# A change to a kernel

A Trainium2 kernel in raw Bass. Each change is traced through the code before it is run; then its result is given, and at the end why.

## The inputs

From the reference program:

~~~python
kernel_name = 'mk_hybrid_d1_jaxref_r8_d0d799'
~~~

The reference program's inputs, by name, type and shape:

~~~text
L0_attn_a_x: float32 [4, 512, 256]
L0_attn_a_Wq_sem: float32 [128, 256]
L0_attn_a_Wk_sem: float32 [128, 256]
L0_attn_a_Wq_geo: float32 [128, 256]
L0_attn_a_Wk_geo: float32 [128, 256]
L0_attn_a_Wv: float32 [256, 256]
L0_attn_a_Wo: float32 [256, 256]
L0_attn_b_Wqg: float32 [256, 3072]
L0_attn_b_Wkv: float32 [256, 3072]
L0_attn_b_Wo: float32 [2048, 256]
L0_attn_b_ls_iaw: float32 [16]
L0_attn_b_ls_hws: float32 [16]
L0_ffn_w1: float32 [704, 256]
L0_ffn_w2: float32 [704, 256]
L0_ffn_w3: float32 [256, 704]
~~~

## The kernel

This version passes the check below. Parts that the changes do not touch are left out, as marked.

~~~python
from contextlib import ExitStack
import concourse.bass as bass
from concourse import mybir
F32 = mybir.dt.float32
F32R = mybir.dt.float32r
BF16 = mybir.dt.bfloat16
F16 = mybir.dt.float16
ALU = mybir.AluOpType
ACT = mybir.ActivationFunctionType
AX = mybir.AxisListType
P = 128
B, S, DM = 4, 512, 256
TOK = B * S
NT = TOK // P
TB = S // P
KD = DM // P
H = 16
DH = 16
NG = B * H // 4
# ... lines 20 to 29 left out
def at(start, n):
    return slice(start, start + n) if isinstance(start, int) else bass.ds(start, n)
def known(v):
    return isinstance(v, int)
# ... lines 34 to 39 left out
def ffn_batches(first, u, batch, loop):
    batch(first, 0, u, ln=u + 1)
    if first:
        with loop(1, B - 1) as b:
            batch(first + b, b, u + b, ln=u + b + 1)
        batch(first + B - 1, B - 1, u + B - 1)
# ... lines 46 to 49 left out
def program(nc, x, consts, wqk, wv, wo_a, w12, w3, wb, wo_b, ls, out, stop=9):
# ... lines 51 to 54 left out
    with ctx:
# ... lines 56 to 60 left out
        xT_hi = sb("xT_hi", [P, KD, TOK], F32R)
        xT_lo = sb("xT_lo", [P, KD, TOK], F32R)
# ... lines 63 to 70 left out
        ident, mask32, sel, ones = (cst[:, i, :] for i in range(4))
# ... lines 72 to 79 left out
        xn = sb("xn", [P, TB, DM])
        ident_h = sb("ident_h", [P, P], F16)
        ls_sb = sb("ls_sb", [P, 2, H])
        head = sb("head", [P, 4, H])
# ... lines 84 to 118 left out
        wob = sb("wob", [P, H, DM])
        wb_raw = sb("wb_raw", [P, KD, HW])
        wob_hi = sb("wob_hi", [P, H, DM], F32R)
        wob_lo = sb("wob_lo", [P, H, DM], F32R)
        bias = sb("bias", [P, TB])
        sq = sb("sq", [P, TB, 2 * DV])
        ss = sb("ss", [P, 3 * TB])
        rs = sb("rs", [P, 3 * TB])
        sa2 = sb("sa2", [P, TB])
        ra = sb("ra", [P, TB])
        qk = sb("qk", [P, TB, 2, DK])
        qk16 = sb("qk16", [P, TB, 6, DK], F16)
        kqT = [sb(f"kqT{i}", [P, 2, S], F16) for i in range(2)]
        qlT = [sb(f"qlT{i}", [P, S], F16) for i in range(2)]
        vn = [sb(f"vn{i}", [P, TB, DV]) for i in range(2)]
        relu = sb("relu", [P, 2, S])
        attn = sb("attn", [P, TB, S])
        silu = sb("silu", [P, S])
        gate = [sb(f"gate{i}", [P, S]) for i in range(2)]
        agg2 = sb("agg2", [P, S])
        gated = sb("gated", [P, S])
        gated_hi = sb("gated_hi", [P, S], F32R)
        gated_lo = sb("gated_lo", [P, S], F32R)
        norm = sb("norm", [P, 3, TB])
        fsig = sb("fsig", [P, 2, S])
# ... lines 144 to 149 stand in the diff
            "const_in", "trig_in", "wqk_in", "wv_in", "woa_in", "ffn_in"))
        x_in = [sem(f"x_in{b}") for b in range(B)]
        half_set, bf_const, wa_hi, wa_lo = (sem(n) for n in ("half_set", "bf_const", "wa_hi", "wa_lo"))
        as_done, as_tot, tot_out, thr_set, below_set, wq_set = (sem(n) for n in (
            "as_done", "as_tot", "tot_out", "thr_set", "below_set", "wq_set"))
        ln_stats, ln_mv, ln_eps, ln_rstd, ln_nmr, ln_xn, ln_tp, ln_hi, ln_lo = (sem(n) for n in (
            "ln_stats", "ln_mv", "ln_eps", "ln_rstd", "ln_nmr", "ln_xn", "ln_tp", "ln_hi", "ln_lo"))
        pj_mm, pj_sem, pj_t, pj_rot, pj_p1, pj_r1, pj_p2, pj_p3, v_mm, v_out = (sem(n) for n in (
            "pj_mm", "pj_sem", "pj_t", "pj_rot", "pj_p1", "pj_r1", "pj_p2", "pj_p3", "v_mm", "v_out"))
        pj_out = [sem(f"pj_out{i}") for i in range(2)]
        ks_ones, vg_pad, vg_set, stack_in = (sem(n) for n in ("ks_ones", "vg_pad", "vg_set", "stack_in"))
        p1_mm, p1_red, m_split, m_tr, m_copied, m_out, m_in = (sem(n) for n in (
            "p1_mm", "p1_red", "m_split", "m_tr", "m_copied", "m_out", "m_in"))
        p2_mm, p2_exp, pv_mm, ot_copied, den_mm, den_out, den_in, den_inv, inv_out, inv_in, inv_mm, rwide_set, ao_set, oa_mm, x_a = (sem(n) for n in (
            "p2_mm", "p2_exp", "pv_mm", "ot_copied", "den_mm", "den_out", "den_in", "den_inv", "inv_out", "inv_in", "inv_mm", "rwide_set", "ao_set", "oa_mm", "x_a"))
        y_out = sem("y_out")
        m3_zero = sem("m3_zero")
        up_mm, sig_set, hid_set, hi_set, lo_set, dn_mm, x_f = (sem(n) for n in (
            "up_mm", "sig_set", "hid_set", "hi_set", "lo_set", "dn_mm", "x_f"))
        wob_in, wob_high, wob_low, wb_in, ls_in, ra_set, ls_exp, r_set, wb_hi, wb_lo = (sem(n) for n in (
            "wob_in", "wob_high", "wob_low", "wb_in", "ls_in", "ra_set", "ls_exp", "r_set", "wb_hi", "wb_lo"))
# ... lines 171 to 174 left out
        sim_mm, relu_set, attn_set, av_mm, agg2_set, gated_set, ghi_set, glo_set, ssum_mm, ssum_out = (sem(n) for n in (
            "sim_mm", "relu_set", "attn_set", "av_mm", "agg2_set", "gated_set", "ghi_set", "glo_set", "ssum_mm", "ssum_out"))
        red_set0, bias_set = sem("kq_red_set"), sem("bias_set")
        norm_set, tanh_set, factor_set, ob_mm, x_b = (sem(n) for n in (
            "norm_set", "tanh_set", "factor_set", "ob_mm", "x_b"))
# ... lines 180 to 184 left out
        LN_BANKS = [5, 6]
# ... lines 186 to 189 left out
        def _(sp):
# ... lines 191 to 217 left out
            def load_stack(k):
# ... lines 219 to 224 left out
                for s, dst, which in ((0, qs, (0, 0, 1, 0, 2, 1)), (1, ks, (0, 1, 0, 2, 0, 1))):
                    for slot, a in enumerate(which):
                        src = scratch[s, a].rearrange("(r h) t -> r h t", h=H)
                        sp.dma_start(dst[slot * DH:(slot + 1) * DH, at(slot_at, 1), :, :].rearrange("p r g t -> p (r g) t"),
                                     src[:, at(head_at, 4), at(token_at, S)]).then_inc(stack_in, 16)
            def move_max(k):
# ... lines 231 to 233 left out
                for a in range(MROWS):
                    if a == 1 and (not known(k) or k >= 1):
                        sp.wait_ge(m_in, read)
                    sp.dma_start(mscratch[at(half_at, 1), a, :].rearrange("o (r c) -> (o r) c", c=P),
                                 mT[a * 16:(a + 1) * 16, :]).then_inc(m_out, 16)
                sp.wait_ge(m_out, written)
                sp.dma_start(qs[KROWS:KROWS + MROWS, at(slot_at, 1), :, :].rearrange("p r g t -> p (r g t)"),
                             mscratch[at(half_at, 1), :, :].rearrange("o a n -> (o a) n")).then_inc(m_in, 16)
# ... lines 242 to 253 left out
            with sp.Fori(1, NG - 3) as k:
# ... lines 255 to 261 left out
            def load_head(h):
                if not known(h) or h:
                    sp.wait_ge(wb_lo, h)
                sp.dma_start(wb_raw[:, :, :], wb[:, at(h, 1), :].rearrange("(k p) o c -> p k (o c)", p=P)).then_inc(wb_in, 16)
            if stop >= 3:
                load_head(0)
                with sp.Fori(1, H) as h:
# ... lines 269 to 273 left out
            elif stop == 3:
                sp.wait_ge(x_b, 2 * B * H)
# ... lines 276 to 284 left out
        def _(pool):
# ... lines 286 to 292 left out
            def ln_rstd_of(u):
                pool.wait_ge(ln_mv, TB * (u + 1))
                pool.tensor_tensor(lnw[:, 0, :], mv[:, :, 1], eps[:, :], ALU.add).then_inc(ln_eps, 1)
                pool.wait_ge(ln_eps, u + 1)
                pool.tensor_tensor(lnw[:, 1, :], lnw[:, 0, :], neghalf[:, 0:TB], ALU.pow).then_inc(ln_rstd, 1)
            pool.wait_ge(half_set, 2)
            for u in range(B):
                ln_rstd_of(u)
# ... lines 301 to 313 left out
            def fill_vg(k, i):
                if not known(k) or k >= 2:
                    pool.wait_ge(pv_mm, k - 1)
                pool.tensor_copy(vg[i][:, :, :, 0:DH],
                                 v_all[:, at(k, 1), :, :].rearrange("p o j (g d) -> p (o j) g d", g=4)).then_inc(vg_set, 1)
            fill_vg(0, 0)
            fill_vg(1, 1)
            with pool.Fori(1, NG // 2) as j:
                fill_vg(2 * j, 0)
                fill_vg(2 * j + 1, 1)
            def low_weights(h):
                two = at(h, 2)
                pool.wait_ge(wob_high, 4)
                pool.tensor_tensor(wob_lo[:, two, :], wob[:, two, :], wob_hi[:, two, :].bitcast(F32), ALU.subtract).then_inc(wob_low, 1)
            ln_rstd_of(B)
            with pool.Fori(B + 1, 3 * B) as u:
                ln_rstd_of(u)
                low_weights(2 * (u - B - 1))
            low_weights(H - 2)
            if stop >= 3:
                def inverse_norms(v):
                    pool.wait_ge(ss_set, v + 1)
                    if not known(v) or v >= 1:
                        pool.wait_ge(vn_set, v)
                    pool.tensor_tensor(rs[:, :], ss[:, :], neghalf[:, 0:3 * TB], ALU.pow).then_inc(rs_set, 1)
                def inverse_aggregate(v):
                    pool.wait_ge(ssum_out, v + 1)
                    if not known(v) or v >= 1:
                        pool.wait_ge(factor_set, v)
                    pool.tensor_tensor(ra[:, :], sa2[:, :], neghalf[:, 0:TB], ALU.pow).then_inc(ra_set, 1)
                def gated_low(v):
                    pool.wait_ge(ghi_set, v + 1)
                    if not known(v) or v >= 1:
                        pool.wait_ge(ob_mm, 2 * v)
                    pool.tensor_tensor(gated_lo[:, :], gated[:, :], gated_hi[:, :].bitcast(F32), ALU.subtract).then_inc(glo_set, 1)
                inverse_norms(0)
                inverse_norms(1)
                gated_low(0)
                inverse_aggregate(0)
                inverse_norms(2)
                with pool.Fori(2, B * H - 1) as u:
                    gated_low(u - 1)
# ... lines 356 to 365 stand in the diff
            act.preload_act_table(ACT.Exp)
            act.wait_ge(const_in, 16)
            act.activation(ident_b[:, :], ident, ACT.Copy).then_inc(bf_const, 1)
            act.activation(mask_b[:, :], mask32, ACT.Copy).then_inc(bf_const, 1)
            act.activation(ident_h[:, :], ident, ACT.Copy).then_inc(bf_const, 1)
            act.wait_ge(wqk_in, 16)
            act.activation(big_hi[:, :], wqk_raw, ACT.Copy).then_inc(wa_hi, 1)
            act.wait_ge(wv_in, 16)
            act.activation(wv_hi[:, :, :].rearrange("p k c -> p (k c)"), wv_raw, ACT.Copy).then_inc(wa_hi, 1)
# ... lines 375 to 381 stand in the diff
            for b in range(B - 1):
                ln_high(b, b)
            act.wait_ge(ffn_in, 3 * 16)
            sum_weights(0)
            sum_weights(1)
            ln_high(B - 1, B - 1)
            sum_weights(2)
            def parts_act(b):
                for s in range(2):
                    n = 2 * b + s
                    act.wait_ge(pj_mm, 3 * n + 1)
                    if not known(b) or b >= 1:
                        act.wait_ge(pj_p3, n - 1)
                    act.activation(rot[:, s, 0], bank[2 + 3 * s][:, :], ACT.Copy).then_inc(pj_sem, 1)
                    act.wait_ge(pj_rot, n + 1)
                    act.wait_ge(pj_sem, n + 1)
                    if not known(b) or b >= 1:
                        act.wait_ge(pj_out[s], b * 3 * 16)
                    act.activation(parts[:, s, 0], rot[:, s], ACT.Copy).then_inc(pj_p1, 1)
                    act.wait_ge(pj_r1, n + 1)
                    act.activation(parts[:, s, 1], rot[:, s], ACT.Copy).then_inc(pj_p2, 1)
            parts_act(0)
            act.wait_ge(as_tot, 1)
            act.activation(total[:, :], bank[1][:, 0:3], ACT.Copy).then_inc(tot_out, 1)
            with act.Fori(1, B) as b:
                parts_act(b)
            def values_out(tiles):
                for t in tiles:
                    act.wait_ge(v_mm, t + 1)
                    act.activation(v_all[:, t // TB * 4:t // TB * 4 + 4, t % TB, :],
                                   bank[V_BANKS[t % 2]][:, 0:DM].rearrange("p (g c) -> p g c", g=4), ACT.Copy).then_inc(v_out, 1)
            def ot_out(k, i):
# ... lines 414 to 416 left out
                act.activation(OTs[:, i], bank[5][:, :], ACT.Copy).then_inc(ot_copied, 1)
# ... lines 418 to 425 left out
            def max_out(k):
# ... lines 427 to 429 left out
                act.activation(mT[:, :], bank[7].bitcast(BF16)[0:MROWS * 16, 0:P], ACT.Copy).then_inc(m_copied, 1)
# ... lines 431 to 444 left out
            def act_group(k, i, between=None):
# ... lines 446 to 449 left out
                if between:
                    between()
# ... lines 452 to 463 left out
            with act.Fori(2, NG // 2 - 1) as j:
# ... lines 465 to 472 left out
            def ffn_high(f, n):
                act.wait_ge(hid_set, n + 1)
                if not known(n) or n >= 3:
                    act.wait_ge(dn_mm, n - 2)
                act.activation(big_hi[:, (f % 3) * S:(f % 3 + 1) * S], hid[:, f % 2], ACT.Copy).then_inc(hi_set, 1)
            def ffn_act(v, b, own, ln=None, last=None):
                for f in range(NF):
                    n = NF * v + f
                    act.wait_ge(up_mm, 2 * n + 1)
                    if not known(n) or n >= 2:
                        act.wait_ge(hid_set, n - 1)
                    act.activation(fsig[:, f % 2], bank[f % 2][:, :], ACT.Sigmoid).then_inc(sig_set, 1)
                    if f or not known(b) or b:
                        ffn_high((f - 1) % NF, n - 1)
                    if known(v) and v == 0 and f >= 2:
                        four = slice(4 * (f - 2), 4 * (f - 1))
                        act.wait_ge(wob_in, 16)
                        act.activation(wob_hi[:, four, :], wob[:, four, :], ACT.Copy).then_inc(wob_high, 1)
                    if ln is not None and f == 3:
                        ln_high(ln, b + 1)
                    if last is not None and f == 5:
                        ln_high(last, b - 1)
# ... lines 495 to 507 stand in the diff
                    act.wait_ge(sim_mm, n + 1)
                    if not known(n) or n >= 2:
                        act.wait_ge(attn_set, n - 1)
                    act.activation(relu[:, j % 2], bank[3 + j % 2], ACT.Relu, bias=bias[:, b:b + 1]).then_inc(relu_set, 1)
                if prv:
                    act.wait_ge(av_mm, u)
                    if not known(u) or u >= 2:
                        act.wait_ge(ssum_mm, u - 1)
                    act.activation(agg2[:, :], bank[5], ACT.Square).then_inc(agg2_set, 1)
                    act.wait_ge(gated_set, u)
                    if not known(u) or u >= 2:
                        act.wait_ge(ob_mm, 2 * (u - 1))
                    act.activation(gated_hi[:, :], gated[:, :], ACT.Copy).then_inc(ghi_set, 1)
                if nxt:
                    act.wait_ge(kqv_mm, u + 2)
                    if not known(u) or u >= 0:
                        act.wait_ge(red_set, u + 1)
                    act.activation(sq[:, :, :].rearrange("p t c -> p (t c)"), psum[:, 0:1024], ACT.Square).then_inc(sq_set, 1)
                if cur:
                    act.wait_ge(tr_mm, u + 1)
                    if not known(u) or u >= 2:
                        act.wait_ge(sim_mm, 4 * (u - 1))
                    act.activation(kqT[p][:, :, :].rearrange("p a t -> p (a t)"), bank[7].bitcast(F16), ACT.Copy).then_inc(tr_out, 1)
                    act.wait_ge(trl_mm, u + 1)
                    act.activation(qlT[p][:, :], bank[4].bitcast(F16)[:, 0:S], ACT.Copy).then_inc(trl_out, 1)
                if prv:
                    act.wait_ge(norm_set, u)
                    act.activation(norm[:, 1, :], norm[:, 0, :], ACT.Tanh).then_inc(tanh_set, 1)
                if nxt:
                    act.wait_ge(gate_mm, u + 2)
                    act.activation(silu[:, :], bank[2], ACT.Silu).then_inc(silu_set, 1)
                if cur:
# ... lines 540 to 542 left out
                if nxt:
# ... lines 544 to 547 left out
                if split:
                    head_high(h + 1)
                if cur:
                    scores_relu(2)
                    scores_relu(3)
                if between:
                    between()
                if nxt:
                    act.wait_ge(qk_set, u + 2)
                    if not known(u) or u >= 0:
                        act.wait_ge(trl_mm, u + 1)
                    act.activation(qk16[:, :, 0:4:2, :], qk[:, :, :, :], ACT.Copy).then_inc(q_hi, 1)
            def head_high(h):
                act.wait_ge(wb_in, 16 * (h + 1))
                if not known(h) or h >= 1:
                    act.wait_ge(gate_mm, B * h)
                act.activation(big_hi[:, 0:KD * HW], wb_raw[:, :, :].rearrange("p k c -> p (k c)"),
                               ACT.Copy).then_inc(wb_hi, 1)
            if stop >= 3:
                act.wait_ge(r_set, 3)
                act.wait_ge(dn_mm, NF * B)
                head_high(0)
                act.preload_act_table(ACT.Silu)
                att_act(-1, 3, True, False, False, False, between=lambda: ln_high(3 * B - 1, B - 1))
                for b in range(B):
                    att_act(0, b, True, True, b > 0, b == 2)
                with act.Fori(1, H - 1) as h:
# ... lines 575 to 584 stand in the diff
            dve.memset(m3[:, :], 0.0).then_inc(m3_zero, 1)
            def ln_stat(u, b):
                for t in range(TB):
                    dve.bn_stats(stats[:, t, :], xres[:, at(b * TB + t, 1), :].rearrange("p o c -> p (o c)")).then_inc(ln_stats, 1)
                dve.wait_ge(ln_stats, TB * (u + 1))
                if not known(u):
                    dve.memset(hold[:, :], 0.0)
                for t in range(TB):
                    dve.bn_aggr(mv[:, t, :], stats[:, t, :]).then_inc(ln_mv, 1)
            def ln_norm(u, b):
                dve.wait_ge(ln_rstd, u + 1)
                dve.scalar_tensor_tensor(lnw[:, 2, :], mv[:, :, 0], -1.0, lnw[:, 1, :], ALU.mult, ALU.mult).then_inc(ln_nmr, 1)
                dve.wait_ge(ln_nmr, u + 1)
                if not known(u) or u >= 1:
                    dve.wait_ge(ln_tp, 2 * u)
                for t in range(TB):
                    dve.tensor_scalar(xn[:, t, :], xres[:, at(b * TB + t, 1), :].rearrange("p o c -> p (o c)"),
                                      lnw[:, 1, t:t + 1], lnw[:, 2, t:t + 1], ALU.mult, ALU.add).then_inc(ln_xn, 1)
# ... lines 603 to 609 stand in the diff
                dve.tensor_tensor(big_lo[:, :], wqk_raw, big_hi[:, :].bitcast(F32), ALU.subtract).then_inc(wa_lo, 1)
                dve.wait_ge(wa_hi, 2)
                dve.tensor_tensor(wv_lo[:, :, :].rearrange("p k c -> p (k c)"), wv_raw,
                                  wv_hi[:, :, :].rearrange("p k c -> p (k c)").bitcast(F32), ALU.subtract).then_inc(wa_lo, 1)
            dve.wait_ge(x_in[0], 16)
            ln_stat(0, 0)
            for b in range(B):
                ln_norm(b, b)
                if b < B - 1:
                    dve.wait_ge(x_in[b + 1], 16)
                    ln_stat(b + 1, b + 1)
                if b == 0:
                    weights_low()
                ln_low(b, b)
            dve.wait_ge(trig_in, 16)
            def third_part(n, s):
                dve.wait_ge(pj_p2, n + 1)
                dve.tensor_tensor(parts[:, s, 2], rot[:, s], parts[:, s, 1], ALU.subtract).then_inc(pj_p3, 1)
            def rope_and_parts(b):
                for s in range(2):
                    n = 2 * b + s
# ... lines 631 to 647 left out
            with dve.Fori(2, B) as b:
# ... lines 649 to 688 left out
            def add_out(k, r):
# ... lines 690 to 692 left out
                rows = xres[:, at((k // 4) * TB + 2 * r, 2), :]
# ... lines 694 to 719 left out
            with dve.Fori(2, NG // 2 - 1) as j:
                dve_group(2 * j, 0)
                dve_group(2 * j + 1, 1)
            dve_group(NG - 2, NG % 2)
            ln_stat(B, 0)
            dve_group(NG - 1, (NG - 1) % 2)
            ln_norm(B, 0)
            invert_wide(NG - 2)
            dve_group(NG, NG % 2)
            normalise(NG - 2, NG % 2)
            invert_wide(NG - 1)
            ln_low(B, 0)
            add_out(NG - 2, 0)
            add_out(NG - 2, 1)
            normalise(NG - 1, (NG - 1) % 2)
            def ffn_low(f, n):
                dve.wait_ge(hi_set, n + 1)
                dve.tensor_tensor(big_lo[:, (f % 3) * S:(f % 3 + 1) * S], hid[:, f % 2],
                                  big_hi[:, (f % 3) * S:(f % 3 + 1) * S].bitcast(F32), ALU.subtract).then_inc(lo_set, 1)
            def ffn_add(v, b):
                dve.wait_ge(dn_mm, NF * (v + 1))
                for r in range(2):
# ... lines 742 to 747 stand in the diff
                    n = NF * v + f
                    dve.wait_ge(sig_set, n + 1)
                    dve.wait_ge(up_mm, 2 * n + 2)
                    if not known(n) or n >= 2:
                        dve.wait_ge(lo_set, n - 1)
# ... lines 753 to 758 stand in the diff
                        add_out(NG - 1, 0)
                        add_out(NG - 1, 1)
                        dve.wait_ge(x_a, 2 * NG)
                    if ln is not None and f == 2:
                        ln_norm(ln, b + 1)
                    if last is not None and f == 2:
                        dve.wait_ge(x_f, 2 * v)
                        dve.memset(hold[:, :], 0.0)
                        ln_stat(last, b - 1)
                    if ln is not None and f == 4:
                        ln_low(ln, b + 1)
                    if last is not None and f == 4:
                        ln_norm(last, b - 1)
                    if last is not None and f == 5:
                        ln_low(last, b - 1)
                if ln is None:
                    ffn_low(NF - 1, n)
                    ffn_add(v, b)
            dve.wait_ge(ls_exp, 2)
            dve.tensor_scalar(head[:, 0, :], head[:, 0, :], 1.0, None, ALU.add).then_inc(r_set, 1)
            dve.wait_ge(r_set, 1)
            dve.reciprocal(head[:, 1, :], head[:, 0, :]).then_inc(r_set, 1)
            dve.wait_ge(r_set, 2)
            dve.tensor_scalar(head[:, 2, :], head[:, 1, :], -1.0, 1.0, ALU.mult, ALU.add).then_inc(r_set, 1)
            dve.wait_ge(x_a, 2 * NG - 2)
            if stop >= 2:
                ffn_batches(0, B, ffn_dve, dve.Fori)
                dve.wait_ge(x_f, 2 * B)
            def head_low(h):
                dve.wait_ge(wb_hi, h + 1)
# ... lines 789 to 795 stand in the diff
                    dve.wait_ge(relu_set, TB * u + j + 1)
                    if j == 0 and past(1):
                        dve.wait_ge(av_mm, u)
                    dve.tensor_tensor(attn[:, j], relu[:, j % 2], relu[:, j % 2], ALU.mult).then_inc(attn_set, 1)
                def add_head(r):
                    dve.wait_ge(ob_mm, 2 * (u - 1) + r + 1)
                    for t in range(2):
                        row = xres[:, ((b - 1) % B) * TB + 2 * r + t, :]
                        last = dve.scalar_tensor_tensor(row, bank[6][:, t * DM:(t + 1) * DM], norm[:, 2, 2 * r + t:2 * r + t + 1],
                                                        row, ALU.mult, ALU.add)
# ... lines 806 to 812 stand in the diff
                        dve.wait_ge(glo_set, u - 1)
                    dve.tensor_tensor(gated[:, :], bank[5], gate[1 - p][:, :], ALU.mult).then_inc(gated_set, 1)
                if cur:
                    dve.wait_ge(q_hi, u + 1)
# ... lines 817 to 823 stand in the diff
                    dve.wait_ge(sq_set, u + 2)
                    if past(0):
                        dve.wait_ge(rs_set, u + 1)
                    dve.tensor_reduce(ss[:, 0:8].rearrange("p (t a) -> p t a", t=TB),
                                      sq[:, :, 0:2 * DK].rearrange("p t (a d) -> p t a d", a=2), AX.X, ALU.add).then_inc(red_set0, 1)
# ... lines 829 to 835 stand in the diff
                    dve.wait_ge(tanh_set, u)
                    dve.scalar_tensor_tensor(norm[:, 2, :], norm[:, 1, :], head[:, 3, at(hp, 1)], ra[:, :],
                                             ALU.mult, ALU.mult).then_inc(factor_set, 1)
                    dve.wait_ge(factor_set, u)
                    add_head(0)
                if cur:
                    square(0)
                    square(1)
                if between:
                    between()
                if nxt:
                    hn = h + (b + 1) // 4
                    dve.wait_ge(rs_set, u + 2)
                    inv_q = rs[:, 0:8].rearrange("p (t a) -> p t a", t=TB)[:, :, 1]
                    dve.tensor_scalar(inv_q, inv_q, head[:, 1, at(hn, 1)], None, ALU.mult).then_inc(rq_set, 1)
                    dve.wait_ge(rq_set, u + 2)
                    dve.tensor_tensor(qk[:, :, :, :], proj[:, :, 0:2 * DK].rearrange("p t (a d) -> p t a d", a=2),
                                      rs[:, 0:8].rearrange("p (t a o) -> p t a o", t=TB, o=1).broadcast_to([P, TB, 2, DK]),
                                      ALU.mult).then_inc(qk_set, 1)
                if cur:
                    square(2)
                if nxt:
                    dve.tensor_tensor(vn[1 - p][:, :, :], proj[:, :, 2 * DK:],
                                      rs[:, 8:12].rearrange("p (t o) -> p t o", o=1).broadcast_to([P, TB, DV]),
                                      ALU.mult).then_inc(vn_set, 1)
                if cur:
# ... lines 862 to 868 stand in the diff
                ln_stat(3 * B - 1, B - 1)
                ln_norm(3 * B - 1, B - 1)
                att_dve(-1, 3, True, False, False, False, between=lambda: ln_low(3 * B - 1, B - 1))
                for b in range(B):
                    att_dve(0, b, True, True, b > 0, b == 2)
# ... lines 874 to 886 stand in the diff
        def _(pe):
            def ln_transpose(u):
                for k in range(KD):
                    pe.wait_ge(ln_xn, TB * (u + 1))
# ... lines 891 to 897 stand in the diff
                if not known(b) or b >= 1:
                    pe.wait_ge(pj_rot, n - 1)
                    pe.wait_ge(pj_sem, n - 1)
                for m in range(3):
                    c = (3 * s + m) * P
                    for i, (w, xt) in enumerate(((big_hi, xT_hi), (big_hi, xT_lo), (big_lo, xT_hi))):
                        for k in range(KD):
                            last = pe.matmul(bank[2 + 3 * s + m][:, :], w[:, k * 768 + c:k * 768 + c + P],
                                             xt[:, k, at(b * S, S)], start=(i == 0 and k == 0), stop=(i == 2 and k == KD - 1))
                    last.then_inc(pj_mm, 1)
            pe.wait_ge(const_in, 16)
            for u in range(B - 1):
                ln_transpose(u)
            pe.wait_ge(wa_lo, 1)
            project_qk(0, 0)
            ln_transpose(B - 1)
            pe.wait_ge(ln_lo, B * KD)
            project_qk(0, 1)
            pe.wait_ge(as_done, 3)
            pe.matmul(bank[1][:, 0:3], ones, asum[:, :], start=True, stop=True).then_inc(as_tot, 1)
            with pe.Fori(1, B) as b:
                project_qk(b, 0)
                project_qk(b, 1)
            def project_v(t):
                if t >= 2:
                    pe.wait_ge(v_out, t - 1)
                for i, (xt, w) in enumerate(((xT_hi, wv_hi), (xT_hi, wv_lo), (xT_lo, wv_hi))):
# ... lines 925 to 933 left out
            def scores1(k, g):
                if g == 0:
                    pe.wait_ge(stack_in, (k + 1) * 12 * 16)
                r = at(k % 4, 1)
# ... lines 938 to 950 left out
            def scores2(k, g):
                if g == 0:
                    pe.wait_ge(m_in, (k + 1) * 16)
                r = at(k % 4, 1)
# ... lines 955 to 1005 left out
            def project_out(k, r):
# ... lines 1007 to 1009 left out
                for t in range(2):
                    last = pe.matmul(bank[OUT_BANKS[at_end(k)][r]][:, t * DM:(t + 1) * DM], values_of(k)[:, (2 * r + t) * P:(2 * r + t + 1) * P],
                                     woa[:, at(k % 4, 1), :].rearrange("p o c -> p (o c)"), start=True, stop=True)
# ... lines 1013 to 1039 left out
            with pe.Fori(2, NG // 2 - 1) as j:
# ... lines 1041 to 1047 left out
            ln_transpose(B)
            for r in range(2):
                project_out(NG - 2, r)
            def ffn_up(f, n, b):
                if not known(n) or n >= 2:
                    pe.wait_ge(hid_set, n - 1)
                for w in range(2):
                    for i, xt in enumerate((xT_hi, xT_lo)):
                        for k in range(KD):
                            last = pe.matmul(bank[2 * w + f % 2][:, :], w12q[:, w, k, f * P:(f + 1) * P], xt[:, k, at(b * S, S)],
                                             start=(i == 0 and k == 0), stop=(i == 1 and k == KD - 1))
                    last.then_inc(up_mm, 1)
            def ffn_down(f, n, v):
                pe.wait_ge(lo_set, n + 1)
                if f == 0 and known(v) and v == 0:
                    pe.wait_ge(x_a, 2 * NG)
                elif f == 0:
                    pe.wait_ge(x_f, 2 * v)
                for t in range(TB):
                    for i, part in enumerate((big_hi, big_lo)):
                        last = pe.matmul(bank[DOWN_BANKS[t // 2]][:, (t % 2) * DM:(t % 2 + 1) * DM],
                                         part[:, (f % 3) * S + t * P:(f % 3) * S + (t + 1) * P], w3q[:, f, :],
                                         start=(f == 0 and t % 2 == 0 and i == 0), stop=(f == NF - 1 and i == 1), skip_group_check=True)
                last.then_inc(dn_mm, 1)
            def ffn_pe(v, b, own, ln=None, last=None):
                pe.wait_ge(ln_lo, 2 * (own + 1))
                for f in range(NF):
                    n = NF * v + f
                    ffn_up(f, n, b)
# ... lines 1077 to 1082 stand in the diff
                        ffn_down(f - 2 + NF, n - 2, v - 1)
                    if ln is not None and f == 3:
                        ln_transpose(ln)
                    if last is not None and f == 5:
                        ln_transpose(last)
                if ln is None:
                    for f in range(NF - 2, NF):
                        ffn_down(f, NF * v + f, v)
            if stop >= 2:
# ... lines 1092 to 1098 stand in the diff
                def project_kqv():
                    if bn == 0:
                        pe.wait_ge(wb_lo, h + 2)
                    if past(0):
                        pe.wait_ge(vn_set, u + 1)
                    for t in range(TB):
                        tok = slice(bn * S + t * P, bn * S + (t + 1) * P)
                        for i, (xt, w) in enumerate(((xT_hi, big_hi), (xT_hi, big_lo), (xT_lo, big_hi))):
                            for k in range(KD):
                                last = pe.matmul(psum[:, t * 2 * DV:(t + 1) * 2 * DV], xt[:, k, tok], w[:, k * HW:k * HW + 2 * DV],
                                                 start=(i == 0 and k == 0), stop=(i == 2 and k == KD - 1))
                    last.then_inc(kqv_mm, 1)
                def project_gate():
                    if past(0):
                        pe.wait_ge(silu_set, u + 1)
                    for i, (w, xt) in enumerate(((big_hi, xT_hi), (big_lo, xT_hi), (big_hi, xT_lo))):
                        for k in range(KD):
                            last = pe.matmul(bank[2], w[:, k * HW + 2 * DV:(k + 1) * HW], xt[:, k, bn * S:(bn + 1) * S],
                                             start=(i == 0 and k == 0), stop=(i == 2 and k == KD - 1))
                    last.then_inc(gate_mm, 1)
                def transpose_kq():
# ... lines 1120 to 1133 left out
                def similarities(j):
                    n = TB * u + j
                    if j == 0:
                        pe.wait_ge(tr_out, u + 1)
                        pe.wait_ge(trl_out, u + 1)
                        if past(1):
                            pe.wait_ge(ssum_out, u)
# ... lines 1141 to 1149 left out
                        if past(1):
                            pe.wait_ge(gated_set, u)
                    last = pe.matmul(bank[5], vn[p][:, j, :], attn[:, j], start=(j == 0), stop=(j == TB - 1))
                    if j == TB - 1:
                        last.then_inc(av_mm, 1)
                def sum_squares():
                    pe.wait_ge(agg2_set, u)
                    pe.wait_ge(relu_set, TB * u - 1)
                    for t in range(TB):
                        last = pe.matmul(bank[3][:, t:t + 1], agg2[:, t * P:(t + 1) * P], ones[:, 0:1], start=True, stop=True)
                    last.then_inc(ssum_mm, 1)
                def project(r):
                    hp = h - (1 if b == 0 else 0)
                    pe.wait_ge(glo_set, u)
                    if r == 1 or past(2):
                        pe.wait_ge(x_b, 2 * (u - 1) + r)
                    for t in range(2):
                        for i, (g, w) in enumerate(((gated_hi, wob_hi), (gated_hi, wob_lo), (gated_lo, wob_hi))):
                            last = pe.matmul(bank[6][:, t * DM:(t + 1) * DM], g[:, (2 * r + t) * P:(2 * r + t + 1) * P],
                                             w[:, at(hp, 1), :].rearrange("p o c -> p (o c)"), start=(i == 0), stop=(i == 2))
# ... lines 1170 to 1180 stand in the diff
                if between:
                    between()
# ... lines 1183 to 1189 stand in the diff
                    aggregate(0)
                    similarities(3)
                    aggregate(1)
                    aggregate(2)
                    aggregate(3)
            if stop >= 3:
                pe.wait_ge(ln_lo, 2 * (3 * B - 1))
                pe.wait_ge(bf_const, 3)
                att_pe(-1, 3, True, False, False, between=lambda: ln_transpose(3 * B - 1))
                pe.wait_ge(wob_low, H // 2)
                for b in range(B):
                    att_pe(0, b, True, True, b > 0)
                with pe.Fori(1, H - 1) as h:
# ... lines 1203 to 1212 stand in the diff
    a = {k: np.asarray(v) for k, v in inputs.items()}
    half = DH // 2
    dim_major = np.array([h * half + d for d in range(half) for h in range(H)])
    swapped = np.array([h * half + (d + half // 2) % half for d in range(half) for h in range(H)])
    wqk = np.concatenate([a["L0_attn_a_Wq_sem"].T[:, dim_major], a["L0_attn_a_Wq_geo"].T[:, dim_major],
                          a["L0_attn_a_Wq_geo"].T[:, swapped], a["L0_attn_a_Wk_sem"].T[:, dim_major],
                          a["L0_attn_a_Wk_geo"].T[:, dim_major], a["L0_attn_a_Wk_geo"].T[:, swapped]], axis=1)
    wo = a["L0_attn_a_Wo"].T.reshape(4, 4, DH, DM)
    wo_a = np.zeros((4, 4, 2 * DH, DM), np.float32)
    wo_a[:, :, :DH] = wo
    wo_a = wo_a.reshape(4, P, DM).transpose(1, 0, 2)
    qg = a["L0_attn_b_Wqg"].reshape(DM, H, DK + DV)
    kv = a["L0_attn_b_Wkv"].reshape(DM, H, DK + DV)
    wb = np.concatenate([kv[:, :, :DK], qg[:, :, :DK], kv[:, :, DK:], qg[:, :, DK:]], axis=2)
    ls = np.broadcast_to(np.stack([a["L0_attn_b_ls_iaw"], a["L0_attn_b_ls_hws"]])[None], (P, 2, H))
    d = np.arange(P) // H
    inv_freq = (np.float32(1.0) / np.float32(10000.0) ** (np.arange(0, half, 2, dtype=np.float32) / np.float32(half))).astype(np.float32)
    angle = (np.arange(S, dtype=np.float32)[None, :] * inv_freq[d % (half // 2)][:, None]).astype(np.float32)
    sign = np.where(d < half // 2, -1.0, 1.0)[:, None]
    i = np.arange(P)
# ... lines 1233 to 1255 left out
~~~

## The check

Each version is built for the chip and then run in the instruction-level simulator with its race detector on. The run must end, and the outputs must be finite and agree with the reference within bounds. A version can fail by a data race, a semaphore race, a deadlock, NaN or inf, wrong values, a read of memory that it has not written, or a refusal by the build. The simulator fills memory that was never written with NaN and refuses most reads of bytes that still belong to an earlier tile. The race detector takes semaphore waits and drains, with what follows from them, as order. Queue order serves between TensorE's matmuls and transposes, except in the row-tile case below; on another engine it does not order a compute instruction's write after an earlier compute instruction's read, whatever the distance. It also counts as data races, when nothing orders them, two engines on one PSUM bank and 32-partition quadrant, reads included; two matmuls from different row tiles of one tiling mode into one bank and quadrant; and two Pool instructions in which different Q7 cores both read or both write the same 16 partitions, the cores being counted from each operand's start partition. A wait on an engine's compute instruction covers its earlier compute instructions. Most reads of SBUF or PSUM bytes last written under another tensor's name are refused, padding included.

## Change 1, to the kernel above

~~~diff
--- before.py
+++ after.py
@@ -144,6 +144,8 @@
         hid = sb("hid", [P, 2, S])
         psum = ctx.enter_context(nc.psum_tensor("psum", [P, 8 * 512], F32))
         bank = [psum[:, i * 512:(i + 1) * 512] for i in range(8)]
+        def ln_banks(u):
+            return (0, 1) if known(u) and u == 3 * B else LN_BANKS
         def values_of(k):
             return ao_last if known(k) and k == NG - 1 else aoT[:, :]
         const_in, trig_in, wqk_in, wv_in, woa_in, ffn_in = (sem(n) for n in (
@@ -356,10 +358,12 @@
                     inverse_aggregate(u - 1)
                     inverse_norms(u + 1)
                 for v in range(B * H - 2, B * H):
+                    if v == B * H - 2:
+                        ln_rstd_of(3 * B)
                     gated_low(v)
                     inverse_aggregate(v)
             if stop >= 4:
-                with pool.Fori(3 * B, 4 * B) as u:
+                with pool.Fori(3 * B + 1, 4 * B) as u:
                     ln_rstd_of(u)
         @block.scalar
         def _(act):
@@ -375,7 +379,7 @@
             def ln_high(u, b):
                 for k in range(KD):
                     act.wait_ge(ln_tp, 2 * u + k + 1)
-                    act.activation(xT_hi[:, k, at(b * S, S)], bank[LN_BANKS[k]], ACT.Copy).then_inc(ln_hi, 1)
+                    act.activation(xT_hi[:, k, at(b * S, S)], bank[ln_banks(u)[k]], ACT.Copy).then_inc(ln_hi, 1)
             def sum_weights(w):
                 act.activation(junk[w], raw[w], ACT.Abs, accum_out=asum[:, w:w + 1]).then_inc(as_done, 1)
                 act.wait_ge(as_done, w + 1)
@@ -495,13 +499,15 @@
                 if ln is None:
                     ffn_high(NF - 1, n)
             def ffn_act_all(first, u):
+                if first:
+                    att_act(H, 0, False, False, True)
                 act.preload_act_table(ACT.Sigmoid)
                 if first == 0:
                     ln_high(u, 0)
                 ffn_batches(first, u, ffn_act, act.Fori)
             if stop >= 2:
                 ffn_act_all(0, B)
-            def att_act(h, b, nxt, cur, prv, split, between=None):
+            def att_act(h, b, nxt, cur, prv, split=False, between=None):
                 u, p = B * h + b, b % 2
                 def scores_relu(j):
                     n = TB * u + j
@@ -575,10 +581,8 @@
                     for b in range(B):
                         att_act(h, b, True, True, True, b == 2)
                 for b in range(B):
-                    att_act(H - 1, b, b < 3, True, True, False)
-                att_act(H, 0, False, False, True, False)
+                    att_act(H - 1, b, b < 3, True, True, between=(lambda: ln_high(3 * B, 0)) if b == 3 else None)
             if stop >= 4:
-                ln_high(3 * B, 0)
                 ffn_act_all(B, 3 * B)
         @block.vector
         def _(dve):
@@ -603,7 +607,7 @@
             def ln_low(u, b):
                 for k in range(KD):
                     dve.wait_ge(ln_hi, 2 * u + k + 1)
-                    dve.tensor_tensor(xT_lo[:, k, at(b * S, S)], bank[LN_BANKS[k]],
+                    dve.tensor_tensor(xT_lo[:, k, at(b * S, S)], bank[ln_banks(u)[k]],
                                       xT_hi[:, k, at(b * S, S)].bitcast(F32), ALU.subtract).then_inc(ln_lo, 1)
             def weights_low():
                 dve.wait_ge(wa_hi, 1)
@@ -742,6 +746,8 @@
                     rows = xres[:, at(b * TB + 2 * r, 2), :]
                     dve.tensor_tensor(rows, bank[DOWN_BANKS[r]].rearrange("p (t c) -> p t c", t=2), rows, ALU.add).then_inc(x_f, 1)
             def ffn_dve(v, b, own, ln=None, last=None):
+                if known(v) and v == B:
+                    att_dve(H, 0, False, False, True, halves=(0,))
                 if ln is not None:
                     ln_stat(ln, b + 1)
                 for f in range(NF):
@@ -753,6 +759,9 @@
                     dve.tensor_tensor(hid[:, f % 2], bank[2 + f % 2][:, :], fsig[:, f % 2], ALU.mult).then_inc(hid_set, 1)
                     if f or not known(b) or b:
                         ffn_low((f - 1) % NF, n - 1)
+                    if known(v) and v == B and f == 1:
+                        att_dve(H, 0, False, False, True, halves=(1,))
+                        dve.wait_ge(x_b, 2 * B * H)
                     if f == 1 and (not known(b) or b):
                         ffn_add(v - 1, b - 1)
                     if f == 1 and known(v) and v == 0:
@@ -789,7 +798,7 @@
                 dve.tensor_tensor(big_lo[:, 0:KD * HW], wb_raw[:, :, :].rearrange("p k c -> p (k c)"),
                                   big_hi[:, 0:KD * HW].bitcast(F32), ALU.subtract).then_inc(wb_lo, 1)
             proj = psum[:, 0:1024].rearrange("p (t c) -> p t c", t=TB)
-            def att_dve(h, b, nxt, cur, prv, split, between=None):
+            def att_dve(h, b, nxt, cur, prv, split=False, between=None, halves=(0, 1)):
                 u, p = B * h + b, b % 2
                 past = lambda n: not known(u) or u >= n
                 def square(j):
@@ -806,7 +815,7 @@
                     last.then_inc(x_b, 1)
                 if cur:
                     dve.tensor_copy(bias[:, b:b + 1], head[:, 2, at(h, 1)]).then_inc(bias_set, 1)
-                if prv:
+                if prv and 0 in halves:
                     dve.wait_ge(agg2_set, u)
                     dve.wait_ge(gate_set, u)
                     if past(2):
@@ -817,7 +826,7 @@
                     dve.tensor_tensor(qk16[:, :, 1:5:3, :], qk[:, :, :, :], qk16[:, :, 0:4:2, :], ALU.subtract).then_inc(q_lo, 1)
                     dve.wait_ge(q_lo, u + 1)
                     dve.tensor_copy(qk16[:, :, 3:6:2, :], qk16[:, :, 2:5:2, :]).then_inc(q_dup, 1)
-                if prv:
+                if prv and 0 in halves:
                     dve.wait_ge(ssum_mm, u)
                     dve.tensor_scalar(sa2[:, :], bank[3][:, 0:TB], NORM_EPS ** 2, None, ALU.max).then_inc(ssum_out, 1)
                 if nxt:
@@ -829,7 +838,7 @@
                     dve.tensor_reduce(ss[:, 8:12], sq[:, :, 2 * DK:], AX.X, ALU.add).then_inc(red_set, 1)
                     dve.wait_ge(red_set, u + 2)
                     dve.tensor_scalar(ss[:, :], ss[:, :], NORM_EPS ** 2, None, ALU.max).then_inc(ss_set, 1)
-                if prv:
+                if prv and 0 in halves:
                     hp = h - (1 if b == 0 else 0)
                     dve.wait_ge(ra_set, u)
                     dve.tensor_tensor(norm[:, 0, :], sa2[:, :], ra[:, :], ALU.mult).then_inc(norm_set, 1)
@@ -862,7 +871,7 @@
                     square(3)
                 if split:
                     head_low(h + 1)
-                if prv:
+                if prv and 1 in halves:
                     add_head(1)
             if stop >= 3:
                 head_low(0)
@@ -874,13 +883,16 @@
                 with dve.Fori(1, H - 1) as h:
                     for b in range(B):
                         att_dve(h, b, True, True, True, b == 2)
-                for b in range(B):
-                    att_dve(H - 1, b, b < 3, True, True, False)
-                att_dve(H, 0, False, False, True, False)
+                att_dve(H - 1, 0, True, True, True)
+                att_dve(H - 1, 1, True, True, True)
+                def first_stat():
+                    dve.wait_ge(x_b, 2 * (B * (H - 1) + 1))
+                    ln_stat(3 * B, 0)
+                att_dve(H - 1, 2, True, True, True, between=first_stat if stop >= 4 else None)
+                if stop >= 4:
+                    ln_norm(3 * B, 0)
+                att_dve(H - 1, 3, False, True, True)
             if stop >= 4:
-                dve.wait_ge(x_b, 2 * B * H)
-                ln_stat(3 * B, 0)
-                ln_norm(3 * B, 0)
                 ln_low(3 * B, 0)
                 ffn_batches(B, 3 * B, ffn_dve, dve.Fori)
         @block.tensor
@@ -891,7 +903,7 @@
                     if not known(u) or u >= 1:
                         pe.wait_ge(ln_lo, 2 * u - 1 + k)
                     for t in range(TB):
-                        last = pe.transpose(bank[LN_BANKS[k]][:, t * P:(t + 1) * P], xn[:, t, k * P:(k + 1) * P], ident)
+                        last = pe.transpose(bank[ln_banks(u)[k]][:, t * P:(t + 1) * P], xn[:, t, k * P:(k + 1) * P], ident)
                     last.then_inc(ln_tp, 1)
             def project_qk(b, s):
                 n = 2 * b + s
@@ -1077,6 +1089,8 @@
                     if known(v) and v == 0 and f == 1:
                         project_out(NG - 1, 0)
                         project_out(NG - 1, 1)
+                    if known(v) and v == B and f < 2:
+                        att_pe(H, 0, False, False, True, halves=(f,))
                     if f >= 2:
                         ffn_down(f - 2, n - 2, v)
                     elif not known(b) or b:
@@ -1092,7 +1106,7 @@
                 pe.wait_ge(rwide_set, 2)
                 pe.wait_ge(ao_set, NG - 2)
                 ffn_batches(0, B, ffn_pe, pe.Fori)
-            def att_pe(h, b, nxt, cur, prv, between=None):
+            def att_pe(h, b, nxt, cur, prv, between=None, halves=(0, 1)):
                 u, p = B * h + b, b % 2
                 bn = (b + 1) % B
                 past = lambda n: not known(u) or u >= n
@@ -1170,11 +1184,11 @@
                     last.then_inc(ob_mm, 1)
                 if nxt:
                     project_kqv()
-                if prv:
+                if prv and 0 in halves:
                     sum_squares()
                 if cur:
                     transpose_kq()
-                if prv:
+                if prv and 0 in halves:
                     project(0)
                 if nxt:
                     project_gate()
@@ -1183,7 +1197,7 @@
                 if cur:
                     similarities(0)
                     similarities(1)
-                if prv:
+                if prv and 1 in halves:
                     project(1)
                 if cur:
                     similarities(2)
@@ -1203,10 +1217,8 @@
                     for b in range(B):
                         att_pe(h, b, True, True, True)
                 for b in range(B):
-                    att_pe(H - 1, b, b < 3, True, True)
-                att_pe(H, 0, False, False, True)
+                    att_pe(H - 1, b, b < 3, True, True, between=(lambda: ln_transpose(3 * B)) if b == 3 and stop >= 4 else None)
             if stop >= 4:
-                ln_transpose(3 * B)
                 ffn_batches(B, 3 * B, ffn_pe, pe.Fori)
 def laid_out(inputs):
     import numpy as np
~~~

### Trace

1. The diff, in order.
 - `ln_banks(u)`: banks 0 and 1 for u = 3B = 12, otherwise 5 and 6.
 - Pool: `ln_rstd_of(12)` moves in front of `gated_low(62)`; the later loop starts at 13.
 - ACT `ln_high`, DVE `ln_low` and PE `ln_transpose` use `ln_banks`.
 - ACT: `att_act(H, 0, ...)` moves into `ffn_act_all`, before the Sigmoid preload; `ln_high(12, 0)` becomes `between` of u = 63.
 - DVE `ffn_dve`: half 0 of u = 64 at the start of v = 4, half 1 at f = 1, then `x_b` 128.
 - `att_dve` and `att_pe`: the `prv` blocks are split by `halves`.
 - DVE tail: `ln_stat(12, 0)` inside u = 62, `ln_norm(12, 0)` after it, `ln_low` after u = 63.
 - PE `ffn_pe`: after `ffn_up` at f = 0 and f = 1 of v = 4, half f of u = 64.
 - PE tail: `ln_transpose(12)` is `between` of u = 63.

2. Does `ln_stat(12, 0)` read finished rows? Batch 0 of head 15 is u = 60, and its `add_head` calls run in `att_dve` at u = 61, taking `x_b` to 2 * 61 = 122. `first_stat` waits `x_b >= 2 * (60 + 1) = 122`. Rewriting `stats` is ordered after the previous `bn_aggr`: `ln_norm(11)` waited `ln_rstd`, which Pool raised only after waiting `ln_mv`. This closes.

3. Can Pool and DVE block each other over `ln_rstd_of(12)`? Pool first finishes its loop with `inverse_norms(63)`, needing `ss_set` 64, which `att_dve` at u = 62 raises before `between`. Pool then waits `ln_mv` 52 from `first_stat`, which needs only `x_b` 122. DVE then waits `rs_set` 64, already given, and finishes u = 62. `ln_norm(12)` waits `ln_rstd` 13. `gated_low(62)` comes afterwards and is needed only from u = 63 on. There is no cycle.

4. Are banks 0 and 1 free for `ln_transpose(12)`? They are `proj`, last written in PE's u = 62 for u = 63, and read by ACT `sq`, DVE `qk` and DVE `vn`. The transpose waits `ln_xn` 52, raised by `ln_norm(12)` after `att_dve(62)`; DVE had waited `sq_set` 64 and done both reads. u = 63 has `nxt` False, so no projection refills them. Overwriting `xT_hi` for batch 0 is also safe, since its last projection was issued in u = 59.
 The following `ffn_up(0)` writes banks 0 and 2; `ffn_pe` first waits `ln_lo >= 2 * (12 + 1) = 26`, so `ln_low(12, 0)` has finished reading banks 0 and 1, and it had waited ACT's `ln_hi`. Bank 2 was last read by Silu during u = 62, before ACT's `ln_hi` for 12. This closes too.

5. Do the moved halves deadlock? ACT at u = 64 waits `av_mm` 64, then `gated_set` 64 and `norm_set` 64. DVE enters `ffn_dve` and runs half 0: `gated`, then `ssum_mm` 64, which PE raises after `ffn_up(0)`. Then `ra_set`, `tanh_set`, `factor_set` and `add_head(0)` follow, the last needing `ob_mm` 127 from PE `project(0)`. Half 1 on PE needs `x_b` 127, which `add_head(0)` gives. DVE then needs `sig_set` 25 for f = 0, which ACT gives after its tanh. Every wait has a producer that can proceed.

6. Bank 3 has a new neighbour. PE for v = 4 issues, in order:
 - `ffn_up(0, 24, 0)`: banks 0 and 2.
 - half 0: `sum_squares` writes `bank[3][:, t:t + 1]` and raises `ssum_mm` to 64; `project(0)` writes bank 6.
 - `ffn_up(1, 25, 0)`: `bank[2 * w + f % 2]` is bank 1 for w = 0 and bank 3 for w = 1.
 - half 1: `project(1)`.
 (NF = 6 follows from f = 2..5 covering 16 heads by fours in `wob_hi`.) DVE reads bank 3 after `ssum_mm` 64: `dve.tensor_scalar(sa2[:, :], bank[3][:, 0:TB], ...).then_inc(ssum_out, 1)`.

7. What orders `ffn_up(1)`'s write of bank 3 after that DVE read? The PE waits in between are:
 - `project(0)`: `glo_set` 64. Pool's `gated_low(63)` waits `ghi_set` 64 and `ob_mm` 126; ACT's `gated_hi` waits `gated_set` 64 from DVE. On DVE the `gated` product stands before the `sa2` read, so this chain reaches only the earlier instruction. Pool's own previous instruction, `inverse_aggregate(62)`, covers `ssum_out` 63, not 64.
 - `project(0)`: `x_b >= 2 * 63 + 0 = 126`, reached by `add_head(1)` of u = 63, before half 0 began.
 - `ffn_up(1)`: `hid_set >= n - 1 = 24`. The first four FFN batches already produced 6 * 4 = 24, so this is met beforehand and says nothing about u = 64.
 For f = 0 of v = 4 neither `project_out` nor `ffn_down` runs, since b = 0 and f < 2, so no further wait arises.

8. Could some other wait carry `ssum_out` 64? Inside attention, `similarities(0)` waits `ssum_out` before reusing bank 3, but `cur` is False at u = 64. `project(1)` waits `x_b` 127, which does cover the read because `add_head(0)` follows it on DVE; but `project(1)` is issued after `ffn_up(1)`. Previously the whole of u = 64, with that wait, preceded any `ffn_up`. Nothing remains that orders them.

9. Is it a conflict in the check's terms? `ffn_up(1)` writes all 512 columns of bank 3 on 128 partitions, and the DVE read takes columns 0 to 3 on the same partitions. The Trainium skill's PSUM page says TensorE writing and VectorE reading one bank and quadrant together is a collision the hardware does not arbitrate, and that guards belong at bank level. Here the bytes overlap as well. In practice the short DVE read probably precedes, because `project(0)` takes many matmuls, so the values may well come out right; the ordering is still absent.

10. Remaining places. `add_head(1)` reads bank 6 before `ln_norm(13)` at f = 2, which gates `ln_transpose(13)` into banks 5 and 6. `ln_stat(13, 1)` reads rows of batch 1, finished by u = 62. The new `x_b` 128 wait stands before any residual add to batch 0. `gated` and `norm` keep their old waits. Pool's range 13..15 with the moved 12 covers each once.

11. Forecast: the layer norm moved early holds and no cycle appears. The split of u = 64 places `ffn_up(1)` between `sum_squares` and `project(1)`'s wait for `x_b` 127, which covers DVE's read of bank 3. That write and read are unordered on every schedule, so the race detector should report a PSUM data race first.

Verdict before the run: it fails with a data race (chance of passing: 5 in 100).

### Result

The version failed with a data race.

~~~text
PsumBankConflict: PSUM bank conflict (core 0): PE WRITE(psum) and the earlier DVE READ(psum) both use PSUM bank 3, partitions 0-31, and nothing orders them: the earlier instruction is DVE instruction #2045 and engine PE is only synchronized with DVE instructions through #2044.
Prior Instruction I-3823 : DVE TensorScalarPtr wait:S[ssum_mm]>=64 out=[dt.float32@sa2_set:[[4, 128], [1, 4]]] in=[dt.float32@psum_set+1536:[[4096, 128], [1, 4]], 0.000000000000000000000001] op0=AluOpType.max reverse0=False op1=AluOpType.bypass reverse1=False apply_transpose=False is_tensor_scalar_addr=False is_scalar_tensor_tensor=False is_tensor_tensor_scan=False negate_second_output=False  update:S[ssum_out]++1
Current Instruction I-7905 :  PE Matmult out=[dt.float32@psum_set+1536:[[4096, 128], [1, 512]]] in=[dt.float32r@xT_hi_set:[[4096, 128], [1, 512]], dt.float32r@w12q_set+1664:[[3072, 128], [1, 128]]] start_tensor_calc=True stop_tensor_calc=False tile_size=(128, 128) tile_position=(0, 0) 
~~~

## Trying a fix

Steps 6 to 8 found it: PE I-7905, `ffn_up(1)` on bank 3, is ordered only through DVE #2044, while the `sa2` read is #2045. PE must wait for that read's `ssum_out` 64 before `ffn_up(1)`; waiting there keeps `ffn_up(0)` early.

~~~diff
--- before.py
+++ after.py
@@ -1086,4 +1086,6 @@
                 for f in range(NF):
                     n = NF * v + f
+                    if known(v) and v == B and f == 1:
+                        pe.wait_ge(ssum_out, B * H)
                     ffn_up(f, n, b)
                     if known(v) and v == 0 and f == 1:
~~~

`ssum_out` rises once for each of u = 1 to 64, so 64 is exactly the increment on the `sa2` read. DVE reaches it after `ssum_mm` 64, which PE raised in half 0, before the new wait, so no cycle forms. The remaining risk is a fault that the first report hid, for instance one resting on the left-out bank lists; the printed waits for banks 5 and 6 close. Chance of passing: 88 in 100.

The patched version passed the check.

The run confirms that the added wait closes the race; the patched version was not run on a chip. It cures the fault and keeps the split of u = 64. "PE must wait for that read's `ssum_out` 64" is too strong: `x_b` 127 would also cover the read. The wait also holds back the w = 0 matmuls into bank 1; inside `ffn_up`, before w = 1, it would spare them. Neither variant was run.

## Why change 1 failed

The deciding rule, from the Trainium skill's PSUM page and the check, is that two engines on one bank and quadrant must be ordered. Before the change, all of u = 64, with `project(1)`'s wait for `x_b` 127, preceded any `ffn_up` of the second FFN. By that page, an overlap in time on a chip would raise `PSUM_COLLISION` and can give wrong read data. That is not run.

The trace in hindsight. The forecast was right; steps 6 and 7 decided it.

Step 7 gives one wrong reason: "neither `project_out` nor `ffn_down` runs, since b = 0 and f < 2". `project_out` is skipped because its guard asks v == 0 and f == 1, while here v = 4 and f = 0; the conclusion stands. Step 8's "preceded any `ffn_up`" is too wide: the first FFN's four batches ran before u = 64, and the sentence holds only for v = 4 on.

Step 9's "probably precedes" is a timing guess, not run: six matmuls in `project(0)` plus four for w = 0 come between. The patched version passed with one more wait, so the check found no fault in it at the places of steps 2 to 5 and 10.

To carry over. When a block that wrote a PSUM bank is split and another matmul producer is interleaved, list each bank and quadrant the new producer writes and find, for each other engine, a wait that covers its last access there: a wait, directly or through a chain of waits, on that instruction or on a later compute instruction or explicit drain of its engine, not on the one just before it.
